# Reordering the prologue of the attention and FFN kernel across the SP, PE, ACT and DVE queues

A Trainium2 kernel in raw Bass, reviewed for correctness before it was run.

## The reference

~~~python
import numpy as np
import jax
import jax.numpy as jnp
def _softmax(x, axis=-1):
    return jax.nn.softmax(x, axis=axis)
def _gelu(x):
    return jax.nn.gelu(x, approximate=True)
def _silu(x):
    return jax.nn.silu(x)
def _sigmoid(x):
    return jax.nn.sigmoid(x)
def _layernorm(x, axis=-1, eps=1e-05):
    m = jnp.mean(x, axis=axis, keepdims=True)
    v = jnp.var(x, axis=axis, keepdims=True)
    return (x - m) / jnp.sqrt(v + eps)
def _scatter_add(tgt, idx, src, axis=0):
    return tgt.at[idx].add(src)
def _segment_sum(src, seg, n):
    return jax.ops.segment_sum(src, seg, n)
kernel_name = 'mk_xattn_ffn_d1_seqx_r8_a6fa22'
def setup_inputs(seed: int=0):
    np.random.seed(seed)
    _w = jnp.asarray
    def _rec_inputs():
        import jax
        import jax.numpy as jnp
        _rk = jax.random.key(seed)
        x = -0.0002928 + 1 * jax.random.normal(jax.random.fold_in(_rk, 1), (8, 256, 128), jnp.float32)
        _lenS = 256 - jax.random.randint(jax.random.fold_in(_rk, 7), (8,), 0, max(1, 256 // 4) + 1, jnp.int32)
        _lenS2 = 512 - jax.random.randint(jax.random.fold_in(_rk, 8), (8,), 0, max(1, 512 // 4) + 1, jnp.int32)
        _ctx_1024P = jax.random.normal(jax.random.fold_in(_rk, 11), (8, 16, 128), jnp.float32)
        _ctx_1024c = jax.random.dirichlet(jax.random.fold_in(_rk, 511), 0.3 * jnp.ones((16,), jnp.float32), (8, 512))
        _ctx_1024t = jnp.einsum('bsk,bkd->bsd', _ctx_1024c, _ctx_1024P)
        _ctx_1024t = _ctx_1024t * jax.lax.rsqrt(jnp.mean(jnp.square(_ctx_1024t)) + 1e-12) * 0.953939
        ctx_1024 = -1.39393e-06 + 0.999914 * (_ctx_1024t + 0.3 * jax.random.normal(jax.random.fold_in(_rk, 611), (8, 512, 128), jnp.float32))
        _validS = jnp.arange(256)[None, :] < _lenS[:, None]
        _validS2 = jnp.arange(512)[None, :] < _lenS2[:, None]
        _causal = jnp.tril(jnp.ones((256, 256), dtype=bool))
        mask_BxSxS2_bf1 = jnp.ones((8, 256, 512), dtype=bool)
        return (x, ctx_1024, mask_BxSxS2_bf1)
    x, ctx_1024, mask_BxSxS2_bf1 = _rec_inputs()
    def _L0_xattn_setup():
        import jax, jax.numpy as jnp
        import numpy as np
        B, S, D, H = (2, 256, 128, 16)
        DH = D // H
        def _split_heads(x):
            b, s, _ = x.shape
            return x.reshape(b, s, H, DH).transpose(0, 2, 1, 3)
        key = jax.random.key(seed)
        ks = jax.random.split(key, 12)
        scale = 1.0 / np.sqrt(D)
        inp = {'attn_from': jax.random.normal(ks[0], (B, S, D), jnp.float32), 'attn_to': jax.random.normal(ks[1], (B, S, D), jnp.float32), 'value': jax.random.normal(ks[2], (B, S, D), jnp.float32), 'mask': jnp.ones((B, S, S), dtype=bool), 'Wq': jax.random.normal(ks[3], (D, D), jnp.float32) * scale, 'bq': jnp.zeros((D,), jnp.float32), 'Wk': jax.random.normal(ks[4], (D, D), jnp.float32) * scale, 'bk': jnp.zeros((D,), jnp.float32), 'Wv': jax.random.normal(ks[5], (D, D), jnp.float32) * scale, 'bv': jnp.zeros((D,), jnp.float32), 'Wo': jax.random.normal(ks[6], (D, D), jnp.float32) * scale, 'bo': jnp.zeros((D,), jnp.float32)}
        return inp
    _L0_xattn_all = _L0_xattn_setup()
    _L0_xattn_in = {k: v for k, v in _L0_xattn_all.items() if k in ('Wq', 'bq', 'Wk', 'bk', 'Wv', 'bv', 'Wo', 'bo')}
    del _L0_xattn_all
    def _L0_ffn_setup():
        import jax, jax.numpy as jnp
        import numpy as np
        B, S, H, F, E, K = (2, 128, 128, 256, 8, 2)
        key = jax.random.key(seed)
        ks = jax.random.split(key, 5)
        scale_h = 1.0 / np.sqrt(H)
        scale_f = 1.0 / np.sqrt(F)
        return {'inputs': jax.random.normal(ks[0], (B, S, H), dtype=jnp.float32), 'router_w': jax.random.normal(ks[1], (H, E), dtype=jnp.float32) * scale_h, 'w1': jax.random.normal(ks[2], (E, H, F), dtype=jnp.float32) * scale_h, 'w3': jax.random.normal(ks[3], (E, H, F), dtype=jnp.float32) * scale_h, 'w2': jax.random.normal(ks[4], (E, F, H), dtype=jnp.float32) * scale_f}
    _L0_ffn_all = _L0_ffn_setup()
    _L0_ffn_in = {k: v for k, v in _L0_ffn_all.items() if k in ('router_w', 'w1', 'w3', 'w2')}
    del _L0_ffn_all
    return {'x': x, 'ctx_1024': ctx_1024, 'mask_BxSxS2_bf1': mask_BxSxS2_bf1, 'L0_xattn_Wq': _L0_xattn_in['Wq'], 'L0_xattn_bq': _L0_xattn_in['bq'], 'L0_xattn_Wk': _L0_xattn_in['Wk'], 'L0_xattn_bk': _L0_xattn_in['bk'], 'L0_xattn_Wv': _L0_xattn_in['Wv'], 'L0_xattn_bv': _L0_xattn_in['bv'], 'L0_xattn_Wo': _L0_xattn_in['Wo'], 'L0_xattn_bo': _L0_xattn_in['bo'], 'L0_ffn_router_w': _L0_ffn_in['router_w'], 'L0_ffn_w1': _L0_ffn_in['w1'], 'L0_ffn_w3': _L0_ffn_in['w3'], 'L0_ffn_w2': _L0_ffn_in['w2']}
def reference(x, ctx_1024, mask_BxSxS2_bf1, L0_xattn_Wq, L0_xattn_bq, L0_xattn_Wk, L0_xattn_bk, L0_xattn_Wv, L0_xattn_bv, L0_xattn_Wo, L0_xattn_bo, L0_ffn_router_w, L0_ffn_w1, L0_ffn_w3, L0_ffn_w2):
    import jax
    import jax.numpy as jnp
    def _L0_xattn_ref(attn_from, attn_to, value, mask, Wq, bq, Wk, bk, Wv, bv, Wo, bo):
        import jax, jax.numpy as jnp
        import numpy as np
        B, S, D, H = (2, 256, 128, 16)
        DH = D // H
        def _split_heads(x):
            b, s, _ = x.shape
            return x.reshape(b, s, H, DH).transpose(0, 2, 1, 3)
        q = _split_heads(attn_from @ Wq.T + bq)
        k = _split_heads(attn_to @ Wk.T + bk)
        v = _split_heads(value @ Wv.T + bv)
        scores = jnp.einsum('bhqd,bhkd->bhqk', q, k) / jnp.sqrt(jnp.float32(DH))
        scores = jnp.where(mask[:, None, :, :], scores, jnp.float32(-1000000000.0))
        attn = jax.nn.softmax(scores, axis=-1)
        ctx = jnp.einsum('bhqk,bhkd->bhqd', attn, v)
        ctx = ctx.transpose(0, 2, 1, 3).reshape(ctx.shape[0], -1, H * DH)
        return ctx @ Wo.T + bo
    def _L0_ffn_ref(inputs, router_w, w1, w3, w2):
        import jax, jax.numpy as jnp
        import numpy as np
        B, S, H, F, E, K = (2, 128, 128, 256, 8, 2)
        b, s, h = inputs.shape
        x = inputs.reshape(-1, h)
        logits = x @ router_w
        top_vals, top_idx = jax.lax.top_k(logits, K)
        importance = jax.nn.softmax(top_vals.astype(jnp.float32), axis=-1).astype(x.dtype)
        one_hot = top_idx[..., None] == jnp.arange(E)[None, None, :]
        combine = jnp.sum(jnp.where(one_hot, importance[..., None], 0.0), axis=1)
        gate = jax.nn.silu(jnp.einsum('th,ehf->etf', x, w1))
        up = jnp.einsum('th,ehf->etf', x, w3)
        expert_out = jnp.einsum('etf,efh->eth', gate * up, w2)
        out = jnp.einsum('te,eth->th', combine, expert_out)
        return out.reshape(b, s, h)
    x = x + _L0_xattn_ref(_layernorm(x, axis=-1), ctx_1024, ctx_1024, mask_BxSxS2_bf1, L0_xattn_Wq, L0_xattn_bq, L0_xattn_Wk, L0_xattn_bk, L0_xattn_Wv, L0_xattn_bv, L0_xattn_Wo, L0_xattn_bo)
    x = x + _L0_ffn_ref(_layernorm(x, axis=-1), L0_ffn_router_w, L0_ffn_w1, L0_ffn_w3, L0_ffn_w2)
    return x
_drawn_inputs = setup_inputs
def setup_inputs(seed=0):
    import zlib
    import numpy as np
    out = dict(_drawn_inputs(seed))
    spreads = {'L0_xattn_bq': (0.0, 0.1),
     'L0_xattn_bk': (0.0, 0.1),
     'L0_xattn_bv': (0.0, 0.1),
     'L0_xattn_bo': (0.0, 0.1)}
    factors = {}
    for name, (base, spread) in spreads.items():
        noise = np.random.default_rng([zlib.crc32(name.encode()), seed]).standard_normal(out[name].shape)
        drawn = base * np.exp(spread * noise) if base else spread * noise
        out[name] = jnp.asarray(drawn.astype(out[name].dtype))
    for name, factor in factors.items():
        out[name] = (out[name] * factor).astype(out[name].dtype)
    return out
~~~

## The kernel before

This version passed the check below.

Parts that the change does not touch are left out, as marked.

~~~python
from contextlib import ExitStack
import concourse.bass as bass
from concourse import mybir
ALU = mybir.AluOpType
ACT = mybir.ActivationFunctionType
AX = mybir.AxisListType
F32 = mybir.dt.float32
F32R = mybir.dt.float32r
BF16 = mybir.dt.bfloat16
I32 = mybir.dt.int32
U32 = mybir.dt.uint32
P = 128
def xattn_ffn_kernel(nc: bass.Bass, x, ctx_t, mask, wq_t, bq, wk_t, bk, wv_t, bv, wo_t, bo, router_w, w13, w2, out):
    B, S, D = x.shape
    S2 = ctx_t.shape[2]
    H, DH = 16, 8
    E = router_w.shape[1]
    WP, _, WN = w13.shape
    F = WN // 2
    NP = H // 2
    G = 2
    J = NP // G
    QT = S // P
    KC = S2 // P
    NT = B * QT
    FT = F // P
    PART = 3
    ROWS = 2 * 6 * DH
    KROWS = ROWS + 2 * PART
    CH = G * KC * J
    TILES = G * J * 2 * QT
    SHIFT = 14
    NST, NS, NPR = 3, 2, 8
    SCALE = float(DH) ** -0.5
    MASKED = 1.0e9 * float(DH) ** 0.5
    EPS = 1e-5
    TC = 4
    TT = NT // TC
    ROUTED = slice(0, NT - QT), slice(NT - QT, NT)
    LEAD = CH - 8
# ... lines 41 to 44 left out
    with ExitStack() as ctx:
        def sb(name, shape, dt):
            return ctx.enter_context(nc.sbuf_tensor(name, shape, dt))
        def pb(name, shape, dt):
            return ctx.enter_context(nc.psum_tensor(name, shape, dt))
        def sem(name):
            return ctx.enter_context(nc.semaphore(name))
# ... lines 52 to 116 left out
        TERMS = ((0, 0, 3), (3, 0, 2), (5, 0, 1)), ((0, 0, 3), (3, 1, 2), (5, 2, 1))
        kd = nc.dram_tensor("k_stack", (6, 2 * DH, NP, S2), BF16, kind="Internal").ap()
        qd = nc.dram_tensor("q_stack", (2, 6, 2, DH, NP, S), BF16, kind="Internal").ap()
        ps_t = [pb(f"ps_t{n}", [P, 512], F32) for n in range(NST)]
        ps_s = [pb(f"ps_s{n}", [P, 512], F32) for n in range(NS)]
        ps_pv = pb("ps_pv", [P, 512], F32)
        ps_a = pb("ps_a", [P, 512], F32)
        ps_b = pb("ps_b", [P, 512], F32)
        s_x = sem("s_x"); s_w = sem("s_w"); s_wf = [sem("s_wf0"), sem("s_wf1")]; s_wh = sem("s_wh"); s_wl = sem("s_wl"); s_w2 = sem("s_w2"); s_zero = sem("s_zero"); s_ctx = sem("s_ctx"); s_mask = sem("s_mask")
        s_const = sem("s_const"); s_idz = sem("s_idz"); s_ones = sem("s_ones")
        s_bvb = sem("s_bvb"); s_obp = sem("s_obp"); s_ob = sem("s_ob"); s_resx = sem("s_resx")
        s_dve = sem("s_dve"); s_pool = sem("s_pool")
        s_mv1 = sem("s_mv1"); s_rs1 = sem("s_rs1"); s_mv2 = sem("s_mv2"); s_rs2 = sem("s_rs2")
        s_xn = sem("s_xn"); s_xnp = sem("s_xnp"); s_xnT = sem("s_xnT")
        s_qp = sem("s_qp"); s_qf = sem("s_qf"); s_kp = sem("s_kp"); s_kf = sem("s_kf")
        s_vp = sem("s_vp"); s_vx = sem("s_vx")
        s_split = sem("s_split"); s_dram = sem("s_dram"); s_stk = [sem("s_stk0"), sem("s_stk1")]
        s_mb = sem("s_mb"); s_mf = sem("s_mf"); s_flag = sem("s_flag")
        s_tile = sem("s_tile"); s_max = sem("s_max"); s_nsp = sem("s_nsp"); s_ntp = sem("s_ntp")
        s_nrow = sem("s_nrow"); s_nst = [sem("s_nst0"), sem("s_nst1")]
# ... lines 137 to 172 left out
        def _(sp):
            def load_ctx(n, par):
                if not isinstance(n, int) or n >= 2:
                    wait_first(sp, s_vp, n - 1)
                sp.dma_start(ctx_sb[par][:, :], ctx_t[n]).then_inc(s_ctx, 16)
            def load_mask(n, par):
                if not isinstance(n, int) or n >= 2:
                    sp.wait_ge(s_mb, n - 1)
                sp.dma_start(mask_sb[:, par], mask_v[:, n]).then_inc(s_mask, 16)
            def to_dram(n):
                if not isinstance(n, int) or n > 0:
# ... lines 184 to 187 left out
                    for e in range(2):
                        sp.dma_start(qd[e, t:t + cnt, e].rearrange("t d p n -> (d p) t n"),
                                     qs[64 * e:64 * e + 64, a:a + cnt, :]).then_inc(s_dram, 16)
                sp.wait_ge(s_split, 6 * n + 6)
                for t, a, cnt in TERMS[0]:
                    sp.dma_start(kd[t:t + cnt].rearrange("t r p n -> (r p) t n"), ks[:, a:a + cnt, :]).then_inc(s_dram, 16)
                sp.wait_ge(s_dram, 16 * (9 * n + 11))
            def stack(n, g, par):
                if not isinstance(n, int) or n >= 2:
                    sp.wait_ge(s_chunk, CH * (n - 2) + CH // G * (g + 1))
                ps = slice(J * g, J * g + J)
                sp.dma_start(kst[par][0:ROWS, ps, :],
                             kd[:, :, ps].rearrange("t r p n -> (t r) p n")).then_inc(s_stk[g], 16)
                sp.dma_start(qst[par][0:ROWS, :, ps, :].rearrange("r e p n -> r e (p n)"),
                             qd[:, :, :, :, ps].rearrange("s t e d p n -> (t e d) s (p n)")).then_inc(s_stk[g], 16)
            def max_rows(n, g, par):
                wait_first(sp, s_nrow, 2 * n + g + 1)
                if not isinstance(n, int) or n >= 2:
                    wait_first(sp, s_chunk, CH * (n - 2) + CH // G * (g + 1))
                for e in range(2):
                    r = PART * e
                    sp.dma_start(qst[par][ROWS + r:ROWS + r + PART, e, J * g:J * g + J, :],
                                 nrow[J * r:J * (r + PART), g, :]).then_inc(s_nst[g], 16)
            def head():
                sp.dma_start(x_sb[:, 0:QT, :], x_v[:, 0:QT, :]).then_inc(s_x, 16)
                sp.dma_start(wq_sb[:, :], wq_t).then_inc(s_w, 16)
                sp.dma_start(bq_sb[:, :], bq.rearrange("(p o) -> p o", o=1)).then_inc(s_w, 16)
                load_ctx(0, 0)
                sp.dma_start(wk_sb[:, :], wk_t).then_inc(s_w, 16)
                sp.dma_start(bk_sb[:, :], bk.rearrange("(p o) -> p o", o=1)).then_inc(s_w, 16)
                sp.wait_ge(s_x, 16)
                sp.dma_start(x_sb[:, QT:NT, :], x_v[:, QT:NT, :]).then_inc(s_x, 16)
                sp.wait_ge(s_ctx, 16)
                load_ctx(1, 1)
                sp.wait_ge(s_zero, 1)
                for e in range(2):
                    sp.dma_start(qd[e, :, 1 - e].rearrange("t d p n -> t d (p n)"),
                                 qst[1][0:6 * DH, 0, :, :].rearrange("r p n -> r (p n)")).then_inc(s_dram, 16)
                sp.wait_ge(s_dram, 32)
                to_dram(0)
                stack(0, 0, 0)
                stack(0, 1, 0)
                for dst, src in ((wv_sb, wv_t), (wo_sb, wo_t), (rw_sb, router_w)):
                    sp.dma_start(dst[:, :], src).then_inc(s_w, 16)
                sp.dma_start(bv_sb[:, :], bv.rearrange("(p o) -> p o", o=1)).then_inc(s_w, 16)
                sp.dma_start(bo_sb[:, :], bo.rearrange("(o d) -> o d", o=1).partition_broadcast(P)).then_inc(s_w, 16)
                load_mask(0, 0)
                sp.wait_ge(s_mask, 16)
                load_mask(1, 1)
                load_ctx(2, 0)
                to_dram(1)
                max_rows(0, 0, 0)
                stack(1, 0, 1)
                sp.wait_ge(s_mask, 32)
                load_mask(2, 0)
            def weights(i):
                for h in range(2):
                    if not isinstance(i, int) or i > 1:
                        sp.wait_ge(s_wl, 2 * (i - 1))
                    sp.dma_start(wst[h][:, :], w13[2 * (i - 1) + h]).then_inc(s_wf[h], 16)
            def body(i, par):
                if early(i, 7):
                    stack(i + 1, 1, 1 - par)
                if in_loop(i):
                    weights(i)
                max_rows(i, 1, par)
                if early(i, 5):
                    sp.wait_ge(s_ctx, 16 * (i + 3))
                    load_ctx(i + 3, 1 - par)
                    sp.wait_ge(s_mask, 16 * (i + 3))
                    load_mask(i + 3, 1 - par)
                if early(i, 6):
                    to_dram(i + 2)
                if early(i, 7):
                    max_rows(i + 1, 0, 1 - par)
                if early(i, 6):
                    stack(i + 2, 0, par)
            batches(sp, head, body)
            sp.dma_start(w2_sb[:, :, :, :], w2.rearrange("e (f p) d -> p e f d", p=P)).then_inc(s_w2, 16)
# ... lines 267 to 271 left out
        def _(pool):
            chain = Chain(s_pool)
            def rstd_of(which, n, moments, done):
                pool.wait_ge(moments, n + 1)
                pool.tensor_tensor(rstd[:, which, :], vareps[:, which, :], minus_half[:, :], ALU.pow).then_inc(done, 1)
            def split(n, par, between=None):
                pool.wait_ge(s_dram, 16 * (9 * n + 2))
                for full, f, o, order in ((s_qf, qf[par], qs, (2, 1, 0)), (s_kf, kf[par], ks, (0, 1, 2))):
                    h, m, l = (o[:, a, :] for a in order)
                    done = 6 * n + (0 if o is qs else 3)
# ... lines 282 to 290 left out
            def head():
# ... lines 292 to 298 left out
                pool.iota(lanei[:, :], pattern=[[1, E]], base=0, channel_multiplier=0).then_inc(s_idz, 1)
                rstd_of(0, 0, s_mv1, s_rs1)
                pool.wait_ge(s_rs1, 1)
                for n in range(2):
                    pool.memset(kst[n][ROWS:P, :, :], 1.0).then_inc(s_const, 1)
                pool.wait_ge(s_const, 2)
                rstd_of(0, 1, s_mv1, s_rs1)
                rstd_of(0, 2, s_mv1, s_rs1)
                split(1, 1)
                pool.wait_ge(s_ob, 1)
                pool.wait_ge(s_x, 32)
                pool.tensor_tensor(res[:, :, :], x_sb[:, :, :],
                                   obias[:, :].rearrange("p (o d) -> p o d", o=1).to_broadcast([P, NT, D]),
                                   ALU.add).then_inc(s_resx, 1)
            def x2_parts(n):
# ... lines 314 to 317 left out
            def body(i, par):
# ... lines 319 to 324 left out
                if early(i, 5):
                    rstd_of(0, i + 3, s_mv1, s_rs1)
                if later(i):
                    x2_parts(i - 1)
# ... lines 329 to 348 left out
        def _(pe):
            def xn_turn(n):
                pe.wait_ge(s_xn, n + 1)
                for t in range(QT):
                    ins = pe.transpose(ps_b[:, t * P:(t + 1) * P], xn[:, t, :], ident[:, :])
                ins.then_inc(s_xnp, 1)
            def q_proj(n):
                pe.wait_ge(s_xnT, n + 1)
                pe.matmul(ps_b[:, 0:S], wq_sb[:, :], xnT[:, :], start=True, stop=True).then_inc(s_qp, 1)
            def k_proj(n, par):
                pe.wait_ge(s_qf, n + 1)
                pe.wait_ge(s_ctx, 16 * (n + 1))
                pe.matmul(ps_b[:, :], wk_sb[:, :], ctx_sb[par][:, :], start=True, stop=True).then_inc(s_kp, 1)
            def v_proj(n, par):
                for c in range(KC):
                    ins = pe.matmul(ps_b[:, c * D:(c + 1) * D], ctx_sb[par][:, c * P:(c + 1) * P], wv_sb[:, :],
                                    start=True, stop=True)
                ins.then_inc(s_vp, 1)
            def mask_sum(n, par):
                pe.wait_ge(s_mb, n + 1)
                both = not isinstance(n, int) or n > 0
                if both:
                    pe.matmul(ps_b[0:1, 0:1], msum[:, 1 - par:2 - par], onesf[:, 0:1], start=True, stop=False)
                pe.matmul(ps_b[0:1, 0:1], msum[:, par:par + 1], onesf[:, 0:1], start=not both, stop=True).then_inc(s_mf, 1)
            def turn_max(n, g, bank):
                pe.wait_ge(s_nsp, 2 * n + g + 1)
# ... lines 375 to 409 left out
            def values(n, k, par):
                g, kc = k // 4, k % 4
                pe.wait_ge(s_exp, CH * n + 4 * k + 4)
                if k == 0:
                    pe.wait_ge(s_vx, n + 1)
                if kc == 0 and (not isinstance(n, int) or n > 0 or g > 0):
                    pe.wait_ge(s_raw, 2 * n + g)
# ... lines 417 to 421 left out
            def turn_raw(n, g):
                pe.wait_ge(s_raw, 2 * n + g + 1)
                for a in range(2 * QT):
                    ins = pe.transpose(ps_a[:, a * P:(a + 1) * P], raw[:, a * P:(a + 1) * P], ident[:, :])
                ins.then_inc(s_rt, 1)
            def turn_att(n):
                pe.wait_ge(s_att, 2 * n + 2)
                for t in range(QT):
                    ins = pe.transpose(ps_a[:, t * P:(t + 1) * P], att[:, t].rearrange("q e p d -> q (e p d)"),
                                       ident[:, :])
                ins.then_inc(s_atp, 1)
            def out_proj(n):
                pe.wait_ge(s_attT, n + 1)
                for t in range(QT):
                    ins = pe.matmul(ps_a[:, t * D:(t + 1) * D], attT[:, t * P:(t + 1) * P], wo_sb[:, :],
                                    start=True, stop=True)
                ins.then_inc(s_op, 1)
            def turn_xn2(n):
                pe.wait_ge(s_xn2, n + 1)
                for t in range(QT):
                    ins = pe.transpose(ps_a[:, t * P:(t + 1) * P], xn2[:, t, :], ident[:, :])
                ins.then_inc(s_x2p, 1)
            def router(n):
                pe.wait_ge(s_x2T, n + 1)
                for t in range(QT):
                    ins = pe.matmul(ps_a[:, t * E:(t + 1) * E], xt2[:, t * P:(t + 1) * P], rw_sb[:, :],
                                    start=True, stop=True)
                ins.then_inc(s_lp, 1)
            def tile_at(i, par, s, masked):
# ... lines 451 to 454 left out
            def steps(i, par, masked):
                for s in range(CH):
# ... lines 457 to 462 left out
                    if s == 2 and early(i, 6):
                        pe.wait_ge(s_kf, i + 3)
                        mask_sum(i + 2, par)
                    if s == 4 and later(i):
                        pe.wait_ge(s_nrow, 2 * i + 1)
# ... lines 468 to 472 left out
                    if s == 10:
                        if early(i, 6):
                            pe.wait_ge(s_flag, i + 3)
                        turn_max(i, 1, ps_b)
                    if s == 16 and later(i):
                        pe.wait_ge(s_res, i)
                        turn_xn2(i - 1)
                    if s == 13 and early(i, 7):
                        pe.wait_ge(s_nrow, 2 * i + 2)
                        v_proj(i + 1, 1 - par)
                    if s == 19 and later(i):
                        router(i - 1)
                    if s == 21 and early(i, 5):
                        pe.wait_ge(s_vx, i + 2)
                        xn_turn(i + 3)
                    if s == 23 and early(i, 5):
                        q_proj(i + 3)
                    if s == 22:
                        if later(i):
                            pe.wait_ge(s_lg, i)
                        else:
                            pe.wait_ge(s_nrow, 1)
                        turn_raw(i, 0)
                    if s == 26 and early(i, 5):
                        k_proj(i + 3, 1 - par)
                    if s == 25 and early(i, 7):
                        pe.wait_ge(s_att, 2 * i + 1)
                        turn_max(i + 1, 0, ps_a)
            def either(cond, emit):
                with pe.If(cond > 0):
                    emit(True)
                with pe.Else():
                    emit(False)
            def head():
                pe.wait_ge(s_idz, 6)
                xn_turn(0)
                pe.wait_ge(s_w, 16 * 4)
                q_proj(0)
                pe.wait_ge(s_const, 2)
                k_proj(0, 0)
                pe.wait_ge(s_kf, 1)
                xn_turn(1)
                q_proj(1)
                k_proj(1, 1)
                pe.wait_ge(s_w, 16 * 9)
                pe.wait_ge(s_bvb, 1)
                pe.matmul(ps_a[:, 0:D], bvb[:, :], wo_sb[:, :], start=True, stop=True).then_inc(s_obp, 1)
                pe.wait_ge(s_kf, 2)
                mask_sum(0, 0)
                pe.wait_ge(s_flag, 1)
                mask_sum(1, 1)
                pe.wait_ge(s_flag, 2)
                v_proj(0, 0)
                def first_tiles(masked):
                    for s in range(LEAD):
                        tile(0, s, 0, masked)
                        if s == 18:
                            pe.wait_ge(s_ob, 1)
                            turn_max(0, 0, ps_a)
                either(pe.value_load(flag[0:1, 0:1]), first_tiles)
                pe.wait_ge(s_vx, 1)
                xn_turn(2)
                q_proj(2)
                k_proj(2, 0)
            def body(i, par):
                last = i + 1 if early(i, 7) else i
                either(pe.value_load(flag[0:1, bass.ds(last, 1)]), lambda masked: steps(i, par, masked))
            batches(pe, head, body)
            values(B - 1, 7, (B - 1) % 2)
            gu = [(ps_t[0], ps_t[1]), (ps_s[0], ps_s[1])]
            eo = [ps_b, ps_pv]
            pe.wait_ge(s_wl, WP)
            pe.wait_ge(s_w2, 16)
            pe.wait_ge(s_x2c, B - 1)
            pe.wait_ge(s_exp, CH * B)
            pe.wait_ge(s_max, TILES * B)
            WE = WP // 2
            def up(tc, e, first):
                xh, xl = x2h[:, bass.ts(tc, TT * P)], x2l[:, bass.ts(tc, TT * P)]
                for f in range(FT):
                    u = FT * e + f
                    col = (e % 2) * F + f * P
                    if not first or u >= 2:
                        pe.wait_ge(s_act, FT * E * tc + u - 1)
                    for k, (w, y) in enumerate(((wh, xh), (wl, xh), (wh, xl))):
                        ins = pe.matmul(gu[f][0][:, :], w[:, e // 2, col:col + P], y, start=(k == 0), stop=(k == 2))
                    ins.then_inc(s_g, 1)
                    if not first or u >= 2:
                        pe.wait_ge(s_hid, FT * E * tc + u - 1)
                    for k, (w, y) in enumerate(((wh, xh), (wl, xh), (wh, xl))):
                        ins = pe.matmul(gu[f][1][:, :], w[:, WE + e // 2, col:col + P], y, start=(k == 0), stop=(k == 2))
                    ins.then_inc(s_u, 1)
            def down(tc, e, first):
                pe.wait_ge(s_hid, FT * (E * tc + e + 1))
# ... lines 567 to 588 left out
            def chunk_of_tokens(tc, first):
                up(tc, 0, first)
                for e in range(E):
# ... lines 592 to 595 left out
                    down(tc, e, first)
            chunk_of_tokens(0, True)
            pe.wait_ge(s_x2c, B)
            with pe.Fori(1, TC) as tc:
                chunk_of_tokens(tc, False)
        @block.scalar
        def _(act):
            def mask_bias(n, par):
                act.wait_ge(s_mask, 16 * (n + 1))
                if not isinstance(n, int) or n >= 2:
                    act.wait_ge(s_mf, n)
                act.activation(mbias[:, n], mask_sb[:, par], ACT.Copy, bias=-MASKED, scale=MASKED,
                               accum_out=msum[:, par:par + 1]).then_inc(s_mb, 1)
            def xnT_copy(n):
                act.wait_ge(s_xnp, n + 1)
                act.activation(xnT[:, :], ps_b[:, 0:S], ACT.Copy).then_inc(s_xnT, 1)
            def q_copy(n, par):
                act.wait_ge(s_qp, n + 1)
                if not isinstance(n, int) or n >= 2:
                    act.wait_ge(s_split, 6 * (n - 2) + 3)
                act.activation(qf[par][:, :], ps_b[:, 0:S], ACT.Identity, bias=bq_sb[:, :]).then_inc(s_qf, 1)
            def k_copy(n, par):
                act.wait_ge(s_kp, n + 1)
                if not isinstance(n, int) or n >= 2:
                    act.wait_ge(s_split, 6 * (n - 2) + 6)
                act.activation(kf[par][:, :], ps_b[:, :], ACT.Identity, bias=bk_sb[:, :]).then_inc(s_kf, 1)
            def v_copy(n, par):
                act.wait_ge(s_vp, n + 1)
                if not isinstance(n, int) or n >= 2:
                    act.wait_ge(s_pv, 8 * (n - 1))
                act.activation(vx[par][:, :, :, :, 0:DH].rearrange("k c p e d -> k (c p e) d"),
                               ps_b[:, :].rearrange("k (h d) -> k h d", d=DH), ACT.Copy).then_inc(s_vx, 1)
            def nrow_copy(n, g, bank):
                act.wait_ge(s_ntp, 2 * n + g + 1)
                if not isinstance(n, int) or n > 0:
                    act.wait_ge(s_nst[g], 2 * 16 * n)
                act.activation(nrow[:, g, :], bank[:, :].bitcast(BF16)[0:2 * PART * J, 0:S],
                               ACT.Copy).then_inc(s_nrow, 1)
            def exp(n, c):
                act.wait_ge(s_chunk, CH * n + c + 1)
                k = (CH * n + c - NPR) // 4 if isinstance(n, int) else 8 * n + (c - NPR) // 4
                if not isinstance(n, int) or k >= 0:
                    act.wait_ge(s_pv, k + 1)
                act.activation(probs[c % NPR][:, :], ps_t[bank_of(c)[0]][:, :], ACT.Exp, scale=SCALE).then_inc(s_exp, 1)
            def raw_copy(n, g):
                act.wait_ge(s_pv, 8 * n + 4 * g + 4)
                if not isinstance(n, int) or n > 0 or g > 0:
                    act.wait_ge(s_rt, 2 * n + g)
                act.activation(raw[:, :], ps_pv[:, :], ACT.Copy).then_inc(s_raw, 1)
            def attT_copy(n):
                act.wait_ge(s_atp, n + 1)
                act.activation(attT[:, :], ps_a[:, 0:S], ACT.Copy).then_inc(s_attT, 1)
            def xt2_copy(n):
                act.wait_ge(s_x2p, n + 1)
                if not isinstance(n, int) or n > 0:
                    act.wait_ge(s_x2c, n)
                    act.wait_ge(s_lp, n)
                act.activation(xt2[:, :], ps_a[:, 0:S], ACT.Copy).then_inc(s_x2T, 1)
            def head():
                act.wait_ge(s_w, 16 * 4)
                xnT_copy(0)
                q_copy(0, 0)
                k_copy(0, 0)
                xnT_copy(1)
                q_copy(1, 1)
                k_copy(1, 1)
                mask_bias(0, 0)
                mask_bias(1, 1)
                act.wait_ge(s_zero, 2)
                v_copy(0, 0)
                nrow_copy(0, 0, ps_a)
                xnT_copy(2)
                q_copy(2, 0)
                k_copy(2, 0)
            def exp_gap(k):
                act.wait_ge(s_gap, k + 1)
                ts = ROUTED[k]
                act.activation(egap[:, ts], gap[:, ts], ACT.Exp).then_inc(s_egap, 1)
            def body(i, par):
                for s in range(CH):
                    exp(i, s)
                    if s == 1 and early(i, 6):
                        mask_bias(i + 2, par)
                    if s == 2 and later(i):
                        raw_copy(i - 1, 1)
                    if s == 6 and later(i):
                        attT_copy(i - 1)
                    if s == 10:
                        nrow_copy(i, 1, ps_b)
                    if s == 13 and early(i, 7):
                        v_copy(i + 1, 1 - par)
                    if s == 16 and later(i):
                        xt2_copy(i - 1)
                    if s == 18:
                        raw_copy(i, 0)
                    if s == 21 and early(i, 5):
                        xnT_copy(i + 3)
                    if s == 23 and early(i, 5):
                        q_copy(i + 3, 1 - par)
                    if s == 25 and early(i, 7):
                        nrow_copy(i + 1, 0, ps_a)
                    if s == 26 and early(i, 5):
                        k_copy(i + 3, 1 - par)
                    if s == 24 and not early(i, 7):
                        exp_gap(0)
# ... lines 701 to 712 left out
            def chunk_of_tokens(tc, first):
                for u in range(FT * E):
# ... lines 715 to 719 left out
                    if first and u == FT * 7 - 1:
                        exp_gap(1)
            chunk_of_tokens(0, True)
            with act.Fori(1, TC) as tc:
                chunk_of_tokens(tc, False)
        @block.vector
        def _(dve):
            chain = Chain(s_dve)
            def moments(which, n, done, stages=range(3)):
                src = (x_sb, res)[which]
                for stage in stages:
                    if stage:
                        chain.settle(dve)
                    if stage == 0:
                        for t in range(QT):
                            ins = dve.bn_stats(stats[:, which, t, :], src[:, 2 * n + t, :])
                        chain.mark(ins)
                    elif stage == 1:
# ... lines 738 to 740 left out
                    else:
                        dve.tensor_scalar(vareps[:, which, :], mv[:, which, :, 1], EPS, None, ALU.add).then_inc(done, 1)
            def scaled(which, src, dst, done):
                for t in range(QT):
                    ins = dve.tensor_scalar(dst[:, t, :], src[t], mv[:, which, t, 0:1], rstd[:, which, t:t + 1],
                                            ALU.subtract, ALU.mult)
                ins.then_inc(done, 1)
            def norm1(n):
                dve.wait_ge(s_rs1, n + 1)
                if not isinstance(n, int) or n > 0:
                    dve.wait_ge(s_xnp, n)
                scaled(0, [x_sb[:, 2 * n + t, :] for t in range(QT)], xn, s_xn)
            def norm2(n):
                dve.wait_ge(s_rs2, n + 1)
# ... lines 755 to 757 left out
            def row_max(n, s):
                g, j, e, t = s // 16, s // 4 % 4, s // 2 % 2, s % 2
                dve.wait_ge(s_tile, TILES * n + s + 1)
                dve.tensor_reduce(nmax[:, g, 2 * t + e, j:j + 1], ps_s[s % NS][:, :], AX.X, ALU.max,
                                  negate=True).then_inc(s_max, 1)
            def max_parts(n, g, stages=range(3)):
                src = nmax[:, g]
                h, m, l = (nsp[:, g, :, a, :] for a in range(PART))
                for stage in stages:
                    if stage == 0:
# ... lines 768 to 770 left out
                        chain.link(dve, dve.tensor_copy(h, src))
                        chain.mark(dve.tensor_tensor(nrest[:, :, :], src, h, ALU.subtract))
                    elif stage == 1:
                        chain.settle(dve)
                        chain.link(dve, dve.tensor_copy(m, nrest[:, :, :]))
                        chain.mark(dve.tensor_tensor(nrest[:, :, :], nrest[:, :, :], m, ALU.subtract))
                    else:
                        chain.settle(dve)
                        dve.tensor_copy(l, nrest[:, :, :]).then_inc(s_nsp, 1)
            def mask_flag(n):
                dve.wait_ge(s_mf, n + 1)
                dve.tensor_scalar(flag[0:1, bass.ds(n, 1)], ps_b[0:1, 0:1], 0.0, None, ALU.is_lt).then_inc(s_flag, 1)
            def normalise(n, g):
                dve.wait_ge(s_rt, 2 * n + g + 1)
                if g == 0 and (not isinstance(n, int) or n > 0):
                    dve.wait_ge(s_atp, n)
                for e in range(2):
                    v = ps_a[:, 2 * P * e:2 * P * (e + 1)].rearrange("q (t j r) -> q t j r", t=QT, j=J)
                    ins = dve.reciprocal(rec[:, e], v[:, :, :, 16 * e + DH])
                chain.link(dve, ins)
                for e in range(2):
                    v = ps_a[:, 2 * P * e:2 * P * (e + 1)].rearrange("q (t j r) -> q t j r", t=QT, j=J)
                    ins = dve.tensor_tensor(
                        att[:, :, e, J * g:J * g + J, :], v[:, :, :, 16 * e:16 * e + DH],
                        rec[:, e].rearrange("q t (j o) -> q t j o", o=1).to_broadcast([P, QT, J, DH]), ALU.mult)
                ins.then_inc(s_att, 1)
            def residual(n):
# ... lines 798 to 800 left out
                r = res[:, bass.ts(n, QT), :]
                dve.tensor_tensor(r, ps_a[:, 0:QT * D].rearrange("q (t d) -> q t d", t=QT), r, ALU.add).then_inc(s_res, 1)
            def norm2_moments(n, stages):
                if 0 in stages:
                    wait_first(dve, s_res, n + 1)
                moments(1, n, s_mv2, stages)
            def logits_copy(n):
                dve.wait_ge(s_lp, n + 1)
                dve.tensor_copy(logits[:, bass.ts(n, QT), :],
                                ps_a[:, 0:QT * E].rearrange("q (t e) -> q t e", t=QT)).then_inc(s_lg, 1)
            def route_top(k):
                ts = ROUTED[k]
# ... lines 813 to 838 left out
                    chain.link(dve, dve.tensor_tensor(c[:, ts, :], c[:, ts, :], over(gate[:, r, ts]), ALU.mult))
                chain.link(dve, dve.tensor_tensor(comb[:, ts, :], comb[:, ts, :], comb2[:, ts, :], ALU.add))
            def split_first():
                for full, f, o, order in ((s_qf, qf[0], qs, (2, 1, 0)), (s_kf, kf[0], ks, (0, 1, 2))):
                    h, m, l = (o[:, a, :] for a in order)
                    dve.wait_ge(full, 1)
                    ins = dve.tensor_copy(h, f[:, :])
                    ins.then_inc(s_split, 1)
                    dve.wait_ge(s_split, 1 if o is qs else 4)
                    chain.link(dve, dve.tensor_tensor(f[:, :], f[:, :], h, ALU.subtract))
                    dve.tensor_copy(m, f[:, :]).then_inc(s_split, 1)
                    dve.wait_ge(s_split, 2 if o is qs else 5)
                    dve.tensor_tensor(l, f[:, :], m, ALU.subtract).then_inc(s_split, 1)
            def max_at(i, s):
                if s + LEAD < TILES:
                    row_max(i, s + LEAD)
                elif early(i, 7):
                    row_max(i + 1, s + LEAD - TILES)
            def head():
                dve.memset(qst[1][:, :, :, :], 0.0).then_inc(s_zero, 1)
                dve.wait_ge(s_x, 16)
                moments(0, 0, s_mv1)
                dve.memset(onesf[:, :], 1.0).then_inc(s_ones, 1)
                norm1(0)
                dve.memset(qst[0][ROWS:P, :, :, :], 0.0)
                dve.memset(vx[0][:, :, :, :, :], 1.0)
                split_first()
                dve.memset(vx[1][:, :, :, :, :], 1.0).then_inc(s_zero, 1)
                dve.wait_ge(s_x, 32)
                moments(0, 1, s_mv1)
                norm1(1)
                moments(0, 2, s_mv1)
                norm1(2)
                dve.wait_ge(s_ones, 1)
                dve.wait_ge(s_w, 16 * 9)
                dve.tensor_scalar(bvb[:, :], onesf[:, :], bv_sb[:, 0:1], None, ALU.mult).then_inc(s_bvb, 1)
                dve.wait_ge(s_obp, 1)
                dve.tensor_tensor(obias[:, :], ps_a[:, 0:D], bo_sb[:, :], ALU.add).then_inc(s_ob, 1)
                mask_flag(0)
                mask_flag(1)
                for s in range(LEAD):
                    row_max(0, s)
                    if s == 15:
                        max_parts(0, 0)
            def body(i, par):
                for s in range(CH):
                    max_at(i, s)
                    if s == 2 and early(i, 6):
                        mask_flag(i + 2)
                    if s == 4 and later(i):
                        normalise(i - 1, 1)
                    if s in (7, 8, 9):
                        max_parts(i, 1, [s - 7])
                    if s == 8 and later(i):
                        residual(i - 1)
                    if s in (10, 11) and later(i):
                        norm2_moments(i - 1, [0] if s == 10 else [1, 2])
                    if s == 13 and later(i):
                        norm2(i - 1)
                    if s in (15, 16) and early(i, 5):
                        moments(0, i + 3, s_mv1, [0] if s == 15 else [1, 2])
                    if s == 19 and early(i, 5):
                        norm1(i + 3)
                    if s == 19 and later(i):
                        logits_copy(i - 1)
                    if s == 20 and not early(i, 7):
                        route_top(0)
                    if s == 22:
                        normalise(i, 0)
                    if s == 24 and not early(i, 7):
# ... lines 909 to 938 left out
            def chunk_of_tokens(tc, first):
# ... lines 940 to 947 left out
                if first:
                    route(1)
            chunk_of_tokens(0, True)
            with dve.Fori(1, TC) as tc:
                chunk_of_tokens(tc, False)
def kernel(x, ctx_1024, mask_BxSxS2_bf1, L0_xattn_Wq, L0_xattn_bq, L0_xattn_Wk, L0_xattn_bk, L0_xattn_Wv, L0_xattn_bv,
# ... lines 954 to 967 left out
    arrays = {
# ... lines 969 to 972 left out
        "wk_t": regrouped(turned(L0_xattn_Wk), (0, 2, 1)), "bk": regrouped(L0_xattn_bk, (0, 2, 1)),
        "wv_t": regrouped(turned(L0_xattn_Wv), (1, 0, 2)),
        "bv": np.ascontiguousarray(L0_xattn_bv),
        "wo_t": turned(L0_xattn_Wo), "bo": np.ascontiguousarray(L0_xattn_bo),
# ... lines 977 to 981 left out
    ins = {n: nc.dram_tensor(f"in_{n}", a.shape, mybir.dt.from_np(a.dtype), kind="ExternalInput").ap()
           for n, a in arrays.items()}
    out = nc.dram_tensor("out_x", arrays["x"].shape, F32, kind="ExternalOutput").ap()
# ... lines 985 to 988 left out
~~~

## The change

The change shortens the time before the first score tiles by reordering the head of four engine queues. The mask, the remaining weights and the biases are loaded early, so that mask sums, flags, the value projection of batch 0 and the output bias run while batch 0 is being split and stacked. The projections for batch 1 follow. Those for batch 2 are slotted between the first score tiles at steps 8, 11 and 14, so PE works on them inside the tile loop instead of after it. ACT and DVE are rearranged to serve PE in the same order.

~~~diff
--- before.py
+++ after.py
@@ -214,27 +214,27 @@
                 sp.dma_start(bq_sb[:, :], bq.rearrange("(p o) -> p o", o=1)).then_inc(s_w, 16)
                 load_ctx(0, 0)
                 sp.dma_start(wk_sb[:, :], wk_t).then_inc(s_w, 16)
                 sp.dma_start(bk_sb[:, :], bk.rearrange("(p o) -> p o", o=1)).then_inc(s_w, 16)
-                sp.wait_ge(s_x, 16)
-                sp.dma_start(x_sb[:, QT:NT, :], x_v[:, QT:NT, :]).then_inc(s_x, 16)
-                sp.wait_ge(s_ctx, 16)
-                load_ctx(1, 1)
                 sp.wait_ge(s_zero, 1)
                 for e in range(2):
                     sp.dma_start(qd[e, :, 1 - e].rearrange("t d p n -> t d (p n)"),
                                  qst[1][0:6 * DH, 0, :, :].rearrange("r p n -> r (p n)")).then_inc(s_dram, 16)
+                load_mask(0, 0)
+                sp.wait_ge(s_x, 16)
+                sp.dma_start(x_sb[:, QT:NT, :], x_v[:, QT:NT, :]).then_inc(s_x, 16)
+                for dst, src in ((wv_sb, wv_t), (wo_sb, wo_t), (rw_sb, router_w)):
+                    sp.dma_start(dst[:, :], src).then_inc(s_w, 16)
+                sp.dma_start(bv_sb[:, :], bv.rearrange("(p o) -> p o", o=1)).then_inc(s_w, 16)
+                sp.dma_start(bo_sb[:, :], bo.rearrange("(o d) -> o d", o=1).partition_broadcast(P)).then_inc(s_w, 16)
+                sp.wait_ge(s_mask, 16)
+                load_mask(1, 1)
+                sp.wait_ge(s_ctx, 16)
+                load_ctx(1, 1)
                 sp.wait_ge(s_dram, 32)
                 to_dram(0)
                 stack(0, 0, 0)
                 stack(0, 1, 0)
-                for dst, src in ((wv_sb, wv_t), (wo_sb, wo_t), (rw_sb, router_w)):
-                    sp.dma_start(dst[:, :], src).then_inc(s_w, 16)
-                sp.dma_start(bv_sb[:, :], bv.rearrange("(p o) -> p o", o=1)).then_inc(s_w, 16)
-                sp.dma_start(bo_sb[:, :], bo.rearrange("(o d) -> o d", o=1).partition_broadcast(P)).then_inc(s_w, 16)
-                load_mask(0, 0)
-                sp.wait_ge(s_mask, 16)
-                load_mask(1, 1)
                 load_ctx(2, 0)
                 to_dram(1)
                 max_rows(0, 0, 0)
                 stack(1, 0, 1)
@@ -507,34 +507,37 @@
                 pe.wait_ge(s_idz, 6)
                 xn_turn(0)
                 pe.wait_ge(s_w, 16 * 4)
                 q_proj(0)
-                pe.wait_ge(s_const, 2)
                 k_proj(0, 0)
                 pe.wait_ge(s_kf, 1)
+                mask_sum(0, 0)
+                pe.wait_ge(s_flag, 1)
+                mask_sum(1, 1)
+                pe.wait_ge(s_w, 16 * 9)
+                pe.wait_ge(s_flag, 2)
+                v_proj(0, 0)
+                pe.wait_ge(s_bvb, 1)
+                pe.matmul(ps_a[:, 0:D], bvb[:, :], wo_sb[:, :], start=True, stop=True).then_inc(s_obp, 1)
+                pe.wait_ge(s_vx, 1)
                 xn_turn(1)
                 q_proj(1)
                 k_proj(1, 1)
-                pe.wait_ge(s_w, 16 * 9)
-                pe.wait_ge(s_bvb, 1)
-                pe.matmul(ps_a[:, 0:D], bvb[:, :], wo_sb[:, :], start=True, stop=True).then_inc(s_obp, 1)
-                pe.wait_ge(s_kf, 2)
-                mask_sum(0, 0)
-                pe.wait_ge(s_flag, 1)
-                mask_sum(1, 1)
-                pe.wait_ge(s_flag, 2)
-                v_proj(0, 0)
+                pe.wait_ge(s_const, 2)
                 def first_tiles(masked):
                     for s in range(LEAD):
                         tile(0, s, 0, masked)
+                        if s == 8:
+                            pe.wait_ge(s_kf, 2)
+                            xn_turn(2)
+                        if s == 11:
+                            q_proj(2)
+                        if s == 14:
+                            k_proj(2, 0)
                         if s == 18:
                             pe.wait_ge(s_ob, 1)
                             turn_max(0, 0, ps_a)
                 either(pe.value_load(flag[0:1, 0:1]), first_tiles)
-                pe.wait_ge(s_vx, 1)
-                xn_turn(2)
-                q_proj(2)
-                k_proj(2, 0)
             def body(i, par):
                 last = i + 1 if early(i, 7) else i
                 either(pe.value_load(flag[0:1, bass.ds(last, 1)]), lambda masked: steps(i, par, masked))
             batches(pe, head, body)
@@ -651,23 +654,23 @@
                     act.wait_ge(s_x2c, n)
                     act.wait_ge(s_lp, n)
                 act.activation(xt2[:, :], ps_a[:, 0:S], ACT.Copy).then_inc(s_x2T, 1)
             def head():
+                xnT_copy(0)
                 act.wait_ge(s_w, 16 * 4)
-                xnT_copy(0)
                 q_copy(0, 0)
                 k_copy(0, 0)
-                xnT_copy(1)
-                q_copy(1, 1)
-                k_copy(1, 1)
                 mask_bias(0, 0)
                 mask_bias(1, 1)
                 act.wait_ge(s_zero, 2)
                 v_copy(0, 0)
-                nrow_copy(0, 0, ps_a)
+                xnT_copy(1)
+                q_copy(1, 1)
+                k_copy(1, 1)
                 xnT_copy(2)
                 q_copy(2, 0)
                 k_copy(2, 0)
+                nrow_copy(0, 0, ps_a)
             def exp_gap(k):
                 act.wait_ge(s_gap, k + 1)
                 ts = ROUTED[k]
                 act.activation(egap[:, ts], gap[:, ts], ACT.Exp).then_inc(s_egap, 1)
@@ -865,18 +868,18 @@
                 split_first()
                 dve.memset(vx[1][:, :, :, :, :], 1.0).then_inc(s_zero, 1)
                 dve.wait_ge(s_x, 32)
                 moments(0, 1, s_mv1)
-                norm1(1)
-                moments(0, 2, s_mv1)
-                norm1(2)
+                mask_flag(0)
+                mask_flag(1)
                 dve.wait_ge(s_ones, 1)
                 dve.wait_ge(s_w, 16 * 9)
                 dve.tensor_scalar(bvb[:, :], onesf[:, :], bv_sb[:, 0:1], None, ALU.mult).then_inc(s_bvb, 1)
+                norm1(1)
+                moments(0, 2, s_mv1)
                 dve.wait_ge(s_obp, 1)
                 dve.tensor_tensor(obias[:, :], ps_a[:, 0:D], bo_sb[:, :], ALU.add).then_inc(s_ob, 1)
-                mask_flag(0)
-                mask_flag(1)
+                norm1(2)
                 for s in range(LEAD):
                     row_max(0, s)
                     if s == 15:
                         max_parts(0, 0)
~~~

## The check

The check is the build for the chip, then a run in the instruction-level simulator with its race detector on. The run must end, and the outputs must be finite and agree with the reference within bounds. The ways it can end:

A. it passes
B. a data race: two accesses to the same memory (SBUF, PSUM or DRAM) that nothing orders, a PSUM bank conflict among them
C. a semaphore race: a wait that different increments can meet, or an increment or clear that is not ordered with a wait and can change what the wait sees
D. deadlock or hang: instructions wait on each other for ever, whether the build finds the cycle, the simulator stops, or the run times out
E. NaN or inf turns up in an output or on the way
F. wrong values: finite, but they differ from the reference by more than the check allows
G. a read of memory that was never written or still holds another tile's data, or an access out of bounds
H. the build refuses the kernel: no space, an operand or instruction that the hardware rules do not allow, or a check of the builder such as low-precision accumulation
I. the chip stops the program with an error

## The review, before the run

**Semaphore `s_w` (highest risk).** Nine DMAs increment it by 16: wq, bq, wk, bk, then wv, wo, rw, bv, bo. PE and ACT wait for `16 * 4` to mean the first four, and PE and DVE wait for `16 * 9` to mean all nine.

Before the change, the second group was issued after `to_dram(0)`. That call waits for `s_split` 6, which needs `k_copy(0, 0)`, which comes after ACT's `wait_ge(s_w, 16 * 4)`. PE's wait for 64 also precedes `k_proj(0, 0)`. So no fifth increment could exist while a wait for 64 was open.

Now SP passes only `wait_ge(s_zero, 1)`, which is DVE's first memset, and `wait_ge(s_x, 16)`, which is the x load. Neither follows from wq, bq, wk or bk landing. Up to nine increments can therefore be in flight against a wait for 64. For example, wq + bq + wk + wv = 64 while bk is still outstanding, and `k_copy(0, 0)` then reads an unlanded `bk_sb`.

The Trainium skill's DMA page says DMAs in flight together are not ordered, even on one queue. It also says two of them sharing a semaphore can satisfy a wait early. The code itself guards `s_x`, `s_ctx` and `s_mask` with a wait before the next DMA (`sp.wait_ge(s_mask, 16)` before `load_mask(1, 1)`). There is no `sp.wait_ge(s_w, 64)`.

**Semaphore `s_ctx`.** `load_ctx(2, 0)` waits only for `s_vp` 1. Previously `v_proj(0, 0)` came after `k_proj(1, 1)` on PE, so `s_vp` 1 implied that `s_ctx` 32 had been seen. Now `v_proj(0, 0)` comes first. The third ctx load can be issued before PE has passed its wait for 32. If load 1 is still in flight, PE's wait for 32 in `k_proj(1, 1)` can then be met by load 0 plus load 2. No visible SP wait on `s_ctx` lies between the two loads.

**Deadlock: walked and not found.**
- PE runs `k_proj(0, 0)`, then `mask_sum(0, 0)` on `s_mb` 1, `s_flag` 1, `mask_sum(1, 1)`, `s_w` 144, `s_flag` 2, `v_proj`, `s_bvb`, and `s_vx` 1.
- DVE reaches `mask_flag(0)` after `split_first` and `s_x` 32, neither of which needs later PE work.
- ACT serves `v_copy(0, 0)` before `xnT_copy(1)`, matching PE.
- `xn_turn(2)` at step 8 needs `norm1(2)`, which DVE issues before its `row_max` loop.
- `k_proj(2, 0)` at step 14 needs `s_ctx` 48 and, through ACT, `s_split` 3. Neither depends on a tile.
- `nrow_copy(0, 0, ps_a)` now follows `k_copy(2, 0)` on ACT, matching steps 14 and 18 on PE.

**PSUM `ps_b`.** `k_copy(0)` → `s_kf` 1 → `mask_sum(0)` → `s_flag` 1 → `mask_sum(1)` → `s_flag` 2 → `v_proj(0)` → `s_vx` 1 → `xn_turn(1)`; then `s_kf` 2 → `xn_turn(2)`. Body step 2 waits for `s_kf` 3. Every reuse is closed.

**PSUM `ps_a`.** The bias product is read before `s_ob` 1, which `turn_max(0, 0, ps_a)` still waits for. Safe.

**`onesf`.** `mask_sum` no longer follows `s_bvb`. The memset precedes `norm1(0)` in the DVE queue, and PE waits for `s_xn` 1, so it is ordered.

**`xn`, `xnT`, `rstd`, `mv`.** `norm1(n)` waits for `s_xnp` n, and `moments(0, 2)` still follows `norm1(1)`. Safe.

**`kst` ones.** `wait_ge(s_const, 2)` moved to before the first tile, so it still precedes every PE read of the ones. Safe.

**`qst[1]` as zero source.** `s_dram` 32 is still awaited before `stack(1, 0, 1)`. Safe.

**Shapes, dtypes, numerics.** The operands and formulas are unchanged. If the loads happen to land in order, the values are right.

**Least trusted place:** the five `s_w` loads now issued straight after the second x load, with `load_ctx(2, 0)` second. A detector that looks only at observed timing might miss both, since the zero memset delays the second group.

A 0.12, B 0.07, C 0.74, D 0.03, E 0.01, F 0.01, G 0.01, H 0.005, I 0.005

Forecast: C.

## The result

The version failed with a semaphore race.

~~~text
SemaphoreRace: PE (I-686) waits for semaphore $101 s_w >= 64, which can be met by SP (I-53) (incremented it to 16), SP (I-54) (incremented it to 32), SP (I-56) (incremented it to 48), SP (I-57) (incremented it to 64) and also by SP (I-56) (incremented it to 48), SP (I-57) (incremented it to 64), SP (I-64) (incremented it to 80), SP (I-65) (incremented it to 96): on hardware the wait may pass after either.
~~~

## The repair

A later version passed the same check. Against the failing version:

~~~diff
--- before.py
+++ after.py
@@ -116,19 +116,19 @@
         part = probs[4:6]
         TERMS = ((0, 0, 3), (3, 0, 2), (5, 0, 1)), ((0, 0, 3), (3, 1, 2), (5, 2, 1))
         kd = nc.dram_tensor("k_stack", (6, 2 * DH, NP, S2), BF16, kind="Internal").ap()
         qd = nc.dram_tensor("q_stack", (2, 6, 2, DH, NP, S), BF16, kind="Internal").ap()
         ps_t = [pb(f"ps_t{n}", [P, 512], F32) for n in range(NST)]
         ps_s = [pb(f"ps_s{n}", [P, 512], F32) for n in range(NS)]
         ps_pv = pb("ps_pv", [P, 512], F32)
         ps_a = pb("ps_a", [P, 512], F32)
         ps_b = pb("ps_b", [P, 512], F32)
-        s_x = sem("s_x"); s_w = sem("s_w"); s_wf = [sem("s_wf0"), sem("s_wf1")]; s_wh = sem("s_wh"); s_wl = sem("s_wl"); s_w2 = sem("s_w2"); s_zero = sem("s_zero"); s_ctx = sem("s_ctx"); s_mask = sem("s_mask")
+        s_x = sem("s_x"); s_w = sem("s_w"); s_vo = sem("s_vo"); s_wf = [sem("s_wf0"), sem("s_wf1")]; s_wh = sem("s_wh"); s_wl = sem("s_wl"); s_w2 = sem("s_w2"); s_zero = sem("s_zero"); s_ctx = sem("s_ctx"); s_mask = sem("s_mask")
         s_const = sem("s_const"); s_idz = sem("s_idz"); s_ones = sem("s_ones")
         s_bvb = sem("s_bvb"); s_obp = sem("s_obp"); s_ob = sem("s_ob"); s_resx = sem("s_resx")
         s_dve = sem("s_dve"); s_pool = sem("s_pool")
         s_mv1 = sem("s_mv1"); s_rs1 = sem("s_rs1"); s_mv2 = sem("s_mv2"); s_rs2 = sem("s_rs2")
         s_xn = sem("s_xn"); s_xnp = sem("s_xnp"); s_xnT = sem("s_xnT")
         s_qp = sem("s_qp"); s_qf = sem("s_qf"); s_kp = sem("s_kp"); s_kf = sem("s_kf")
         s_vp = sem("s_vp"); s_vx = sem("s_vx")
         s_split = sem("s_split"); s_dram = sem("s_dram"); s_stk = [sem("s_stk0"), sem("s_stk1")]
         s_mb = sem("s_mb"); s_mf = sem("s_mf"); s_flag = sem("s_flag")
@@ -217,21 +217,21 @@
                 sp.dma_start(bk_sb[:, :], bk.rearrange("(p o) -> p o", o=1)).then_inc(s_w, 16)
                 sp.wait_ge(s_zero, 1)
                 for e in range(2):
                     sp.dma_start(qd[e, :, 1 - e].rearrange("t d p n -> t d (p n)"),
                                  qst[1][0:6 * DH, 0, :, :].rearrange("r p n -> r (p n)")).then_inc(s_dram, 16)
                 load_mask(0, 0)
                 sp.wait_ge(s_x, 16)
                 sp.dma_start(x_sb[:, QT:NT, :], x_v[:, QT:NT, :]).then_inc(s_x, 16)
                 for dst, src in ((wv_sb, wv_t), (wo_sb, wo_t), (rw_sb, router_w)):
-                    sp.dma_start(dst[:, :], src).then_inc(s_w, 16)
-                sp.dma_start(bv_sb[:, :], bv.rearrange("(p o) -> p o", o=1)).then_inc(s_w, 16)
-                sp.dma_start(bo_sb[:, :], bo.rearrange("(o d) -> o d", o=1).partition_broadcast(P)).then_inc(s_w, 16)
+                    sp.dma_start(dst[:, :], src).then_inc(s_vo, 16)
+                sp.dma_start(bv_sb[:, :], bv.rearrange("(p o) -> p o", o=1)).then_inc(s_vo, 16)
+                sp.dma_start(bo_sb[:, :], bo.rearrange("(o d) -> o d", o=1).partition_broadcast(P)).then_inc(s_vo, 16)
                 sp.wait_ge(s_mask, 16)
                 load_mask(1, 1)
                 sp.wait_ge(s_ctx, 16)
                 load_ctx(1, 1)
                 sp.wait_ge(s_dram, 32)
                 to_dram(0)
                 stack(0, 0, 0)
                 stack(0, 1, 0)
                 load_ctx(2, 0)
@@ -507,31 +507,32 @@
                 pe.wait_ge(s_idz, 6)
                 xn_turn(0)
                 pe.wait_ge(s_w, 16 * 4)
                 q_proj(0)
                 k_proj(0, 0)
                 pe.wait_ge(s_kf, 1)
                 mask_sum(0, 0)
                 pe.wait_ge(s_flag, 1)
                 mask_sum(1, 1)
-                pe.wait_ge(s_w, 16 * 9)
+                pe.wait_ge(s_vo, 16 * 5)
                 pe.wait_ge(s_flag, 2)
                 v_proj(0, 0)
                 pe.wait_ge(s_bvb, 1)
                 pe.matmul(ps_a[:, 0:D], bvb[:, :], wo_sb[:, :], start=True, stop=True).then_inc(s_obp, 1)
                 pe.wait_ge(s_vx, 1)
                 xn_turn(1)
                 q_proj(1)
-                k_proj(1, 1)
                 pe.wait_ge(s_const, 2)
                 def first_tiles(masked):
                     for s in range(LEAD):
                         tile(0, s, 0, masked)
+                        if s == 1:
+                            k_proj(1, 1)
                         if s == 8:
                             pe.wait_ge(s_kf, 2)
                             xn_turn(2)
                         if s == 11:
                             q_proj(2)
                         if s == 14:
                             k_proj(2, 0)
                         if s == 18:
                             pe.wait_ge(s_ob, 1)
@@ -866,29 +867,29 @@
                 dve.memset(qst[0][ROWS:P, :, :, :], 0.0)
                 dve.memset(vx[0][:, :, :, :, :], 1.0)
                 split_first()
                 dve.memset(vx[1][:, :, :, :, :], 1.0).then_inc(s_zero, 1)
                 dve.wait_ge(s_x, 32)
                 moments(0, 1, s_mv1)
                 mask_flag(0)
                 mask_flag(1)
                 dve.wait_ge(s_ones, 1)
-                dve.wait_ge(s_w, 16 * 9)
+                dve.wait_ge(s_vo, 16 * 5)
                 dve.tensor_scalar(bvb[:, :], onesf[:, :], bv_sb[:, 0:1], None, ALU.mult).then_inc(s_bvb, 1)
                 norm1(1)
                 moments(0, 2, s_mv1)
                 dve.wait_ge(s_obp, 1)
                 dve.tensor_tensor(obias[:, :], ps_a[:, 0:D], bo_sb[:, :], ALU.add).then_inc(s_ob, 1)
                 norm1(2)
                 for s in range(LEAD):
                     row_max(0, s)
-                    if s == 15:
-                        max_parts(0, 0)
+                    if s in (15, 16):
+                        max_parts(0, 0, [0] if s == 15 else [1, 2])
             def body(i, par):
                 for s in range(CH):
                     max_at(i, s)
                     if s == 2 and early(i, 6):
                         mask_flag(i + 2)
                     if s == 4 and later(i):
                         normalise(i - 1, 1)
                     if s in (7, 8, 9):
                         max_parts(i, 1, [s - 7])
~~~

## Which parts matter

Each of these was run through the same check:

- the repair without its part at lines 516 to 516 (from `pe.wait_ge(s_w, 16 * 9)`) of the failing version: deadlocked ("DeadlockException: Deadlock detected! / simulate(): machine quiescent with 19 timeline(s) still parked — deadlock: /   core 0 I-390: parked on SemWait { wait: SyncWait { sync_type: semaphore, id: 128, ant_name: Some("s_qf"), wait_mode: sem_ge_imm, wait_value: Some(2), wait_reg: None }, receive_overhead_ns: 35 }")
- the repair without its part at lines 524 to 524 (from `k_proj(1, 1)`) of the failing version: failed with a data race ("PsumBankConflict: PSUM bank conflict (core 0): Activation READ(ps_b) and the earlier PE WRITE(ps_b) both use PSUM bank 7, partitions 0-31, and nothing orders them: the earlier instruction is PE instruction #19 and engine Activation is only synchronized with PE instructions through #16. Two engines may not access one 2048-byte PSUM bank within the same 32-partition quadrant at the same time, reads included and whether or not their bytes overlap (here partitions 0-127 on PE and 0-127 on Activation): the bank is one single-ported RAM per partition and the h")
- the repair without its part at lines 529 to 529 (from `if s == 8:`) of the failing version: deadlocked ("DeadlockException: Deadlock detected! / simulate(): machine quiescent with 23 timeline(s) still parked — deadlock: /   core 0 I-102: parked on SemWait { wait: SyncWait { sync_type: semaphore, id: 133, ant_name: Some("s_split"), wait_mode: sem_ge_imm, wait_value: Some(12), wait_reg: None }, receive_overhead_ns: 0 }")
- the repair without its part at lines 875 to 885 (from `dve.wait_ge(s_w, 16 * 9)`) of the failing version: deadlocked ("DeadlockException: Deadlock detected! / simulate(): machine quiescent with 15 timeline(s) still parked — deadlock: /   core 0 I-387: parked on SemWait { wait: SyncWait { sync_type: semaphore, id: 120, ant_name: Some("s_mv1"), wait_mode: sem_ge_imm, wait_value: Some(3), wait_reg: None }, receive_overhead_ns: 35 }")
- only the part of the repair at lines 125 to 125 (from `s_x = sem("s_x"); s_w = sem("s_w"); s_wf = [sem("s_wf0"), sem("s_wf1")`) of the failing version: failed with a semaphore race, as before
- only the part of the repair at lines 524 to 524 (from `k_proj(1, 1)`) of the failing version: failed with a semaphore race, as before

## Why

The fault is in the counting on `s_w`. Nine DMAs from SP each add 16 to it: `wq`, `bq`, `wk` and `bk` first, then the loop over `wv`, `wo` and `rw`, then `bv` and `bo`. PE and ACT both use `wait_ge(s_w, 16 * 4)` to mean that the first four have landed.

In the version before the change, that meaning was enforced. The second five were issued after `to_dram(0)`, which waits for `s_split` to reach `6 * n + 6`, that is 6. DVE raises it to 6 only at the end of `split_first()`, which needs `k_copy(0, 0)`. That copy comes after ACT's own wait for 64, and it needs `k_proj(0, 0)`, which PE issues after its wait for 64. No fifth increment could exist until both waits had passed.

After the change, SP reaches the loop over `wv_sb`, `wo_sb` and `rw_sb` after `sp.wait_ge(s_zero, 1)` and `sp.wait_ge(s_x, 16)`. Neither says anything about `s_w`. All nine loads can then be in flight while PE waits for 64.

The tool's message gives the arithmetic. One set that meets the wait is the first four increments. The other is I-56, I-57, I-64 and I-65. I-64 and I-65 are the ones that raised the count to 80 and 96, the fifth and sixth on `s_w`, so by code order they are `wv` and `wo`. Then `wk` + `bk` + `wv` + `wo` is 4 × 16 = 64 with `wq` and `bq` still outstanding, and `q_proj(0)` follows the wait directly. The wait for `16 * 9` was sound, because it needs all nine.

The repair puts the five later loads on a new semaphore `s_vo`, and PE and DVE wait for `s_vo` at `16 * 5`. `s_w` then has only four increments in total, so 64 can be met in one way only. The same holds for 80 on `s_vo`. This is a cure and not a silencing: each wait now needs every increment its semaphore ever receives.

The runs of parts agree. Declaring `s_vo` alone leaves the race. The two waits must move with the increments:
- With PE's `wait_ge(s_w, 16 * 9)` kept, `s_w` stops at 64. PE never gets to `xn_turn(1)` and `q_proj(1)`, which come later in its code, and a wait for `s_qf` 2 stays parked.
- With DVE's wait kept, `moments(0, 2, s_mv1)` after it never runs, and a wait for `s_mv1` 3 stays parked. That part also holds the `max_parts` edit, which was not run on its own.

By the code, moving `k_proj(1, 1)` into `first_tiles` at `s == 1` is not part of the cure: it changes no increment of `s_w` and no wait on it. Removing it at its old place, with nothing else, leaves the race. The PSUM conflict on `ps_b` and the deadlock on `s_split` 12 come from half a move. The former run emits `k_proj(1, 1)` twice, and the latter never emits it. Neither shows that the old place was wrong.

The `s_vo` edits without the move and without the `max_parts` split were not run. Nor was the smaller alternative of `sp.wait_ge(s_w, 16 * 4)` ahead of the five loads. ACT's wait for 64 has the same weakness by the code, but the message names only PE.

`load_ctx(2, 0)` after `load_ctx(1, 1)`, with no visible SP wait on `s_ctx` between them, stands in the repaired version too, which passed.

## On a chip

It could do harm on a chip: PE could pass the wait and run `q_proj(0)` on a `wq_sb` that has not fully landed, or ACT could add a stale bias, giving wrong values without an error. This rests on the Trainium skill's page "DMA: Bandwidth & Descriptors", which says DMAs finish in no fixed order and reports stale reads on trn2 when two in flight share a semaphore. How often the timing of this kernel would bring it about is not shown.

## The review in hindsight

The review named the fault and chose the right letter. The deciding step was to ask what SP had really waited for before the fifth increment: "Neither follows from wq, bq, wk or bk landing." It also showed why the old order was safe, through `to_dram(0)`, `s_split` 6 and ACT's wait. Its example, `wq` + `bq` + `wk` + `wv`, differs from the tool's set but is the same fault.

Its second suspicion, `s_ctx`, is not confirmed. The review wrote that the wait for 32 "can then be met by load 0 plus load 2", yet the same order of loads remains in the repaired version, which passed. "No visible SP wait" was accurate for waits on `s_ctx`. The pass does not settle what a chip would do.

The deadlock walk and the `ps_b` chain are not contradicted by any run. The failing run reported only the race, so it does not confirm them either.

## What to carry to other kernels

When DMA loads are moved earlier in a queue, list every increment on their semaphore and every wait below the final total. For each such wait, find what keeps the later increments from being issued before it passes, or before the increments it counts have landed; here that was a dependency through three other engines, and the move removed it. Where loads in flight together serve waits at different points, give each group its own semaphore, so that every wait asks for the whole total. Move the waits together with the increments: a wait left on the old semaphore deadlocked in two of the runs above.
